# Reordering of the FFN key product on the tensor engine (columns 0 and 1 interleaved, row-maxima rounds and maxima transpose moved) and of the matching relu and mix steps on the vector engine

A Trainium2 kernel in raw Bass, reviewed for correctness before it was run.

## The reference

~~~python
import numpy as np
import jax
import jax.numpy as jnp
def _softmax(x, axis=-1):
    return jax.nn.softmax(x, axis=axis)
def _gelu(x):
    return jax.nn.gelu(x, approximate=True)
def _silu(x):
    return jax.nn.silu(x)
def _sigmoid(x):
    return jax.nn.sigmoid(x)
def _layernorm(x, axis=-1, eps=1e-05):
    m = jnp.mean(x, axis=axis, keepdims=True)
    v = jnp.var(x, axis=axis, keepdims=True)
    return (x - m) / jnp.sqrt(v + eps)
def _scatter_add(tgt, idx, src, axis=0):
    return tgt.at[idx].add(src)
def _segment_sum(src, seg, n):
    return jax.ops.segment_sum(src, seg, n)
kernel_name = 'mk_flamingo_gated_d1_seqx_r2_40905b'
def setup_inputs(seed: int=0):
    np.random.seed(seed)
    _w = jnp.asarray
    def _rec_inputs():
        import jax
        import jax.numpy as jnp
        _rk = jax.random.key(seed)
        x = -0.0002928 + 1 * jax.random.normal(jax.random.fold_in(_rk, 1), (4, 2048, 512), jnp.float32)
        _lenS = 2048 - jax.random.randint(jax.random.fold_in(_rk, 7), (4,), 0, max(1, 2048 // 4) + 1, jnp.int32)
        _lenS2 = 154 - jax.random.randint(jax.random.fold_in(_rk, 8), (4,), 0, max(1, 154 // 4) + 1, jnp.int32)
        _ctx_1024P = jax.random.normal(jax.random.fold_in(_rk, 11), (4, 16, 512), jnp.float32)
        _ctx_1024c = jax.random.dirichlet(jax.random.fold_in(_rk, 511), 0.3 * jnp.ones((16,), jnp.float32), (4, 154))
        _ctx_1024t = jnp.einsum('bsk,bkd->bsd', _ctx_1024c, _ctx_1024P)
        _ctx_1024t = _ctx_1024t * jax.lax.rsqrt(jnp.mean(jnp.square(_ctx_1024t)) + 1e-12) * 0.953939
        ctx_1024 = 4.13588e-05 + 0.999923 * (_ctx_1024t + 0.3 * jax.random.normal(jax.random.fold_in(_rk, 611), (4, 154, 512), jnp.float32))
        _g = jax.random.normal(jax.random.fold_in(_rk, 9001), (2, 1), jnp.float32)
        _g = jnp.sign(_g) * jnp.maximum(jnp.abs(_g), 1.0) + (_g == 0) * 1.0
        g_xattn = _g[0]
        g_ffn = _g[1]
        return (x, ctx_1024, g_xattn, g_ffn)
    x, ctx_1024, g_xattn, g_ffn = _rec_inputs()
    def _L0_xattn_setup():
        import jax, jax.numpy as jnp
        import numpy as np
        D_MODEL = 512
        N_HEADS = 16
        D_HEAD = D_MODEL // N_HEADS
        key = jax.random.key(seed)
        ks = jax.random.split(key, 6)
        query = jax.random.normal(ks[0], (2, 1024, D_MODEL), dtype=jnp.float32)
        context = jax.random.normal(ks[1], (2, 2048, D_MODEL), dtype=jnp.float32)
        s = 1.0 / np.sqrt(D_MODEL)
        Wq = jax.random.normal(ks[2], (D_MODEL, D_MODEL), dtype=jnp.float32) * s
        Wk = jax.random.normal(ks[3], (D_MODEL, D_MODEL), dtype=jnp.float32) * s
        Wv = jax.random.normal(ks[4], (D_MODEL, D_MODEL), dtype=jnp.float32) * s
        Wo = jax.random.normal(ks[5], (D_MODEL, D_MODEL), dtype=jnp.float32) * s
        return {'query': query, 'context': context, 'Wq': Wq, 'Wk': Wk, 'Wv': Wv, 'Wo': Wo}
    _L0_xattn_all = _L0_xattn_setup()
    _L0_xattn_in = {k: v for k, v in _L0_xattn_all.items() if k in ('Wq', 'Wk', 'Wv', 'Wo')}
    del _L0_xattn_all
    def _L0_ffn_setup():
        import jax, jax.numpy as jnp
        import numpy as np
        DIM = 512
        def _reference_tuple_inner(x, W_r, W_k, W_v, mu_r, mu_k):
            B, T, C = x.shape
            x_prev = jnp.concatenate([jnp.zeros((B, 1, C), x.dtype), x[:, :-1, :]], axis=1)
            xr = mu_r * x + (1.0 - mu_r) * x_prev
            xk = mu_k * x + (1.0 - mu_k) * x_prev
            r = jax.nn.sigmoid(jnp.einsum('btc,dc->btd', xr, W_r))
            k = jnp.einsum('btc,dc->btd', xk, W_k)
            k_act = jnp.square(jax.nn.relu(k))
            out = r * jnp.einsum('btc,dc->btd', k_act, W_v)
            new_state = x[:, -1, :]
            return (out, new_state)
        key = jax.random.key(seed)
        ks = jax.random.split(key, 6)
        B, T, C = (8, 1024, DIM)
        x = jax.random.normal(ks[0], (B, T, C), dtype=jnp.float32)
        s = 1.0 / np.sqrt(C)
        W_r = jax.random.uniform(ks[1], (C, C), jnp.float32, -s, s)
        W_k = jax.random.uniform(ks[2], (C, C), jnp.float32, -s, s)
        W_v = jax.random.uniform(ks[3], (C, C), jnp.float32, -s, s)
        mu_r = jax.random.uniform(ks[4], (C,), jnp.float32)
        mu_k = jax.random.uniform(ks[5], (C,), jnp.float32)
        return {'x': x, 'W_r': W_r, 'W_k': W_k, 'W_v': W_v, 'mu_r': mu_r, 'mu_k': mu_k}
    _L0_ffn_all = _L0_ffn_setup()
    _L0_ffn_in = {k: v for k, v in _L0_ffn_all.items() if k in ('W_r', 'W_k', 'W_v', 'mu_r', 'mu_k')}
    del _L0_ffn_all
    return {'x': x, 'ctx_1024': ctx_1024, 'g_xattn': g_xattn, 'g_ffn': g_ffn, 'L0_xattn_Wq': _L0_xattn_in['Wq'], 'L0_xattn_Wk': _L0_xattn_in['Wk'], 'L0_xattn_Wv': _L0_xattn_in['Wv'], 'L0_xattn_Wo': _L0_xattn_in['Wo'], 'L0_ffn_W_r': _L0_ffn_in['W_r'], 'L0_ffn_W_k': _L0_ffn_in['W_k'], 'L0_ffn_W_v': _L0_ffn_in['W_v'], 'L0_ffn_mu_r': _L0_ffn_in['mu_r'], 'L0_ffn_mu_k': _L0_ffn_in['mu_k']}
def reference(x, ctx_1024, g_xattn, g_ffn, L0_xattn_Wq, L0_xattn_Wk, L0_xattn_Wv, L0_xattn_Wo, L0_ffn_W_r, L0_ffn_W_k, L0_ffn_W_v, L0_ffn_mu_r, L0_ffn_mu_k):
    import jax
    import jax.numpy as jnp
    def _L0_xattn_ref(query, context, Wq, Wk, Wv, Wo):
        import jax, jax.numpy as jnp
        import numpy as np
        D_MODEL = 512
        N_HEADS = 16
        D_HEAD = D_MODEL // N_HEADS
        B, T_q, D = query.shape
        T_c = context.shape[1]
        Q = (query @ Wq.T).reshape(B, T_q, N_HEADS, D_HEAD)
        K = (context @ Wk.T).reshape(B, T_c, N_HEADS, D_HEAD)
        V = (context @ Wv.T).reshape(B, T_c, N_HEADS, D_HEAD)
        scale = jnp.sqrt(jnp.asarray(D_HEAD, dtype=query.dtype))
        scores = jnp.einsum('bqhd,bkhd->bhqk', Q, K) / scale
        attn = jax.nn.softmax(scores, axis=-1)
        out = jnp.einsum('bhqk,bkhd->bqhd', attn, V).reshape(B, T_q, D)
        return out @ Wo.T
    def _L0_ffn_ref(x, W_r, W_k, W_v, mu_r, mu_k):
        import jax, jax.numpy as jnp
        import numpy as np
        DIM = 512
        def _reference_tuple_inner(x, W_r, W_k, W_v, mu_r, mu_k):
            B, T, C = x.shape
            x_prev = jnp.concatenate([jnp.zeros((B, 1, C), x.dtype), x[:, :-1, :]], axis=1)
            xr = mu_r * x + (1.0 - mu_r) * x_prev
            xk = mu_k * x + (1.0 - mu_k) * x_prev
            r = jax.nn.sigmoid(jnp.einsum('btc,dc->btd', xr, W_r))
            k = jnp.einsum('btc,dc->btd', xk, W_k)
            k_act = jnp.square(jax.nn.relu(k))
            out = r * jnp.einsum('btc,dc->btd', k_act, W_v)
            new_state = x[:, -1, :]
            return (out, new_state)
        return _reference_tuple_inner(x, W_r, W_k, W_v, mu_r, mu_k)[0]
    x = x + jnp.tanh(g_xattn[0]) * _L0_xattn_ref(_layernorm(x, axis=-1), ctx_1024, L0_xattn_Wq, L0_xattn_Wk, L0_xattn_Wv, L0_xattn_Wo)
    x = x + jnp.tanh(g_ffn[0]) * _L0_ffn_ref(_layernorm(x, axis=-1), L0_ffn_W_r, L0_ffn_W_k, L0_ffn_W_v, L0_ffn_mu_r, L0_ffn_mu_k)
    return x
_drawn_inputs = setup_inputs
def setup_inputs(seed=0):
    import zlib
    import numpy as np
    out = dict(_drawn_inputs(seed))
    spreads = {}
    factors = {'L0_ffn_W_r': 3.328, 'L0_ffn_mu_r': 7.489}
    for name, (base, spread) in spreads.items():
        noise = np.random.default_rng([zlib.crc32(name.encode()), seed]).standard_normal(out[name].shape)
        drawn = base * np.exp(spread * noise) if base else spread * noise
        out[name] = jnp.asarray(drawn.astype(out[name].dtype))
    for name, factor in factors.items():
        out[name] = (out[name] * factor).astype(out[name].dtype)
    return out
~~~

## The kernel before

This version passed the check below.

Parts that the change does not touch are left out, as marked.

~~~python
from contextlib import ExitStack
import concourse.bass as bass
from concourse import mybir
F32 = mybir.dt.float32
F32R = mybir.dt.float32r
F16 = mybir.dt.float16
ALU = mybir.AluOpType
ACT = mybir.ActivationFunctionType
AX = mybir.AxisListType
HI, LO = 0, 1
PRODUCTS = ((HI, HI), (HI, LO), (LO, HI))
def flamingo_block(nc, x, ctx_tokens, g_xattn, g_ffn, Wq, Wk, Wv, Wo, W_r, W_k, W_v, mu_r, mu_k, out):
    B, T, D = x.shape
    S = ctx_tokens.shape[1]
    H = 16
    DH = D // H
    P = 128
    C = D // P
    G = H // 4
    N = 512
    TT = N // P
    BLOCKS = B * T // N
    PER_BATCH = T // N
    TAIL = 32
    OVER = P + TAIL - S
    SCALE = float(DH) ** -0.5
    EPS = 1e-5
# ... lines 28 to 30 left out
    k_scratch = nc.dram_tensor("k_scratch", [B, P, 2, G, P], F32, kind="Internal").ap()
    kt_scratch = nc.dram_tensor("kt_scratch", [P, 2, G, B * TAIL], F32, kind="Internal").ap()
    v_scratch = nc.dram_tensor("v_scratch", [B, P, 2, D], F16, kind="Internal").ap()
    vt_scratch = nc.dram_tensor("vt_scratch", [B, TAIL, 2, D], F16, kind="Internal").ap()
    with ExitStack() as ctx:
        def sb(name, shape, dt):
            return ctx.enter_context(nc.sbuf_tensor(name, shape, dt))
        def psum(name):
            return ctx.enter_context(nc.psum_tensor(name, [P, 512], F32))
        def sem(name):
            return ctx.enter_context(nc.semaphore(name))
# ... lines 42 to 44 left out
        with nc.sbuf_tensor("x2_before", [P, C * N - 2 * C], F32), nc.sbuf_tensor("x2", [P, C, N + 1], F32) as x2:
# ... lines 46 to 137 left out
        SCORE_UNITS = G * 5
        score_bank = [s_bank[n % 4] for _ in range(G) for n in range(5)]
        ROUNDS = [[(g, t) for t in range(3)] for g in range(3)] + [[(g, 3) for g in range(3)], [(3, t) for t in range(3)], [(3, 3)]]
        MAX_UNITS = 4 * len(ROUNDS)
# ... lines 142 to 146 left out
        K_BANK = [g_bank[n] for n in (0, 1, 0, 1)]
        R_BANK = [g_bank[n] for n in (0, 1, 0, 1)]
        V_BANK = {True: [g_bank[n] for n in (0, 1, 0, 0)], False: [g_bank[n] for n in (0, 1, 0, 1)]}
        WO_BANK = {True: [g_bank[n] for n in (0, 1, 0, 1)], False: [g_bank[n] for n in (0, 1, 0, 1)]}
        Q_BANK = {True: [g_bank[n] for n in (1, 0, 1, 1)], False: [g_bank[n] for n in (1, 0, 1, 0)]}
        K_LOADS, V_LOADS = 7, 5
# ... lines 153 to 156 left out
        EARLY_UNITS, ALL_UNITS = C * len(early), C * len(weights)
# ... lines 158 to 171 left out
        TILES, COLUMN = (1, 2, 2), (0, 2 * P, 0)
        FIRST_TILE, FIRST_UNIT = (0, 1, 3), (0, G + 1, 2 * G + 3)
        KV_UNITS = 3 * G + 5
# ... lines 175 to 182 left out
        def _(sp):
# ... lines 184 to 238 left out
            for col, g in enumerate((g_xattn, g_ffn)):
                sp.dma_start(gate[:, col:col + 1], g.rearrange("(a n) -> a n", a=1).to_broadcast([P, 1])).then_inc(small_loaded, 16)
            for n, m in enumerate((mu_r, mu_k)):
                sp.dma_start(mu[:, n, :], m.rearrange("(c p) -> p c", p=P), allow_slow_non_contiguous=True).then_inc(small_loaded, 16)
            for t in range(TT):
# ... lines 244 to 258 left out
            def step(i, ffn, pre):
# ... lines 260 to 292 left out
                keep_x1(i)
            step(0, False, True)
            with sp.Fori(1, BLOCKS - 1) as i:
                step(i, True, True)
            step(BLOCKS - 1, True, False)
            for t in range(TT):
                store_out(BLOCKS - 1, t)
            for t in range(TT):
                sp.wait_ge(out_stored[t], 16 * BLOCKS)
        @block.gpsimd
        def _(pool):
            done = [0]
            def link(ins):
                done[0] += 1
                ins.then_inc(chain["pool"], 1)
                pool.wait_ge(chain["pool"], done[0])
            link(nc.gpsimd.memset(ident[:, :], 0.0))
# ... lines 310 to 330 left out
            pool.wait_ge(ident_ready, 1)
            link(nc.gpsimd.memset(flag[:, 0:BLOCKS:PER_BATCH], 0.0))
            link(nc.gpsimd.memset(carry[:, :], 0.0))
            link(nc.gpsimd.memset(mm[:, :, :], 0.0))
# ... lines 335 to 348 left out
            def difference(i, c):
                if c == 0:
                    pool.wait_ge(x2_ready, i * TT + TT)
                    pool.wait_ge(x2_first, i + 1)
                elif c == 1:
                    pool.wait_ge(attn_hi, (i + 1) * G)
                nc.gpsimd.tensor_tensor(diff[c], x2[:, c, 1:N + 1], x2[:, c, 0:N], ALU.subtract).then_inc(diff_ready, 1)
# ... lines 356 to 358 left out
            def k2_square(i, c):
                pool.wait_ge(relu_ready, i * C + c + 1)
                nc.gpsimd.tensor_tensor(k2[c % 2], k2[c % 2], k2[c % 2], ALU.mult).then_inc(k2_ready, 1)
            def k2_low(i, c):
                pool.wait_ge(k2_hi, i * C + c + 1)
                nc.gpsimd.tensor_tensor(buf1[:, LO, c, :], k2[c % 2], buf1[:, HI, c, :].bitcast(F32), ALU.subtract).then_inc(k2_lo, 1)
            def attn_low(i, g):
                pool.wait_ge(attn_hi, i * G + g + 1)
                nc.gpsimd.tensor_tensor(buf3[:, LO, g, :], attn32, buf3[:, HI, g, :].bitcast(F32), ALU.subtract).then_inc(attn_lo, 1)
            def output(i, t):
                if t == TT - 1:
# ... lines 370 to 382 left out
            def step(i, ffn, pre):
# ... lines 384 to 406 left out
                if ffn:
                    output(i - 1, TT - 1)
            step(0, False, True)
            with pool.Fori(1, BLOCKS - 1) as i:
                step(i, True, True)
            step(BLOCKS - 1, True, False)
            k2_parts(BLOCKS - 1)
            for t in range(TT):
                output(BLOCKS - 1, t)
        @block.scalar
        def _(act):
# ... lines 418 to 428 left out
            def ctx_high(item):
                for m in range(TILES[item]):
                    col = COLUMN[item] + P * m
                    act.wait_ge(ctx_transposed, FIRST_TILE[item] + m + 1)
                    if item == 2:
                        act.wait_ge(kv_done, G + 1)
                    high(buf3[:, HI, :, col:col + P], ctx_bank[m][:, :].rearrange("p (c n) -> p c n", c=C), ctx_hi)
            def keys_high(item):
                width = P * TILES[item]
# ... lines 438 to 475 left out
            def norm2(i, t, pre):
                if t >= 2:
                    act.wait_ge(x2_done, i * TT + t - 1)
                elif pre:
                    act.wait_ge(xT_done, (i + 1) * TT + t + 1)
                act.wait_ge(norm_ready[1], i * TT + t + 1)
# ... lines 482 to 519 left out
            def attn_high(i, g):
                act.wait_ge(attn32_ready, i * G + g + 1)
                high(buf3[:, HI, g, :], attn32, attn_hi)
            def x2_copy(i, t):
                act.wait_ge(x2_done, i * TT + t + 1)
# ... lines 525 to 532 left out
            def xk_high(i, c):
                mix_high(i, buf3, c, xk_bank, xk_mixed, xk_hi)
            def mT_copy(i):
                act.wait_ge(mT_done, i + 1)
# ... lines 537 to 542 left out
            for g in range(G):
                q_split(0, g, False)
            def step(i, ffn, pre):
                if not ffn:
                    for u in late_units(0):
                        weight_high(u)
# ... lines 549 to 570 left out
                for g in range(1, G):
                    exps(i, g, 0)
                    exps(i, g, 1)
                    attn_high(i, g - 1)
                    if pre and g == 3:
                        xT_high(i + 1, 0)
                    exps(i, g, 2)
# ... lines 578 to 587 left out
                if pre:
                    for t in range(1, TT):
                        xT_high(i + 1, t)
                if not ffn:
                    for u in late_units(1 + G):
                        weight_high(u)
# ... lines 594 to 607 left out
                xk_high(i, 3)
            step(0, False, True)
            with act.Fori(1, BLOCKS - 1) as i:
                step(i, True, True)
            step(BLOCKS - 1, True, False)
            for c in range(C):
                xr_high(BLOCKS - 1, c)
            for c in range(C):
                k2_high(BLOCKS - 1, c)
            for t in range(TT):
                tanh_r(BLOCKS - 1, t)
        @block.vector
        def _(dve):
# ... lines 621 to 624 left out
            def weight_low(units):
                for u in units:
                    dve.wait_ge(w_hi, u + 1)
                    wT, cols = weights[u // C][1], slice(P * (u % C), P * (u % C) + P)
                    src = w_bank(u)[:, :].rearrange("p (c n) -> p c n", c=C)
                    if u // C in gate_of:
                        nc.vector.scalar_tensor_tensor(wT[:, LO, :, cols], src, gate_of[u // C], wT[:, HI, :, cols].bitcast(F32),
                                                       ALU.mult, ALU.subtract).then_inc(w_lo, 1)
                    else:
                        low(wT[:, LO, :, cols], src, wT[:, HI, :, cols], w_lo)
            def ctx_low(item):
                for m in range(TILES[item]):
                    cols = slice(COLUMN[item] + P * m, COLUMN[item] + P * m + P)
                    dve.wait_ge(ctx_hi, FIRST_TILE[item] + m + 1)
                    low(buf3[:, LO, :, cols], ctx_bank[m][:, :].rearrange("p (c n) -> p c n", c=C), buf3[:, HI, :, cols], ctx_lo)
            def keys_low(item):
                cols = slice(COLUMN[item], COLUMN[item] + P * TILES[item])
                for g in range(G):
                    u = FIRST_UNIT[item] + g
                    dve.wait_ge(kv_hi, u + 1)
                    low(buf4[:, LO, g, cols], s_bank[u % 3][:, 0:P * TILES[item]], buf4[:, HI, g, cols], kv_lo)
            def values_low(item):
                for m in range(TILES[item]):
# ... lines 648 to 680 left out
            dve.wait_ge(gates_ready, 1)
            nc.vector.tensor_scalar(gate[:, 2:3], gate_tanh[:, 0:1], 1.0, None, ALU.mult).then_inc(dve_small, 1)
            nc.vector.tensor_scalar(gate[:, 3:4], gate_tanh[:, 1:2], 0.5, None, ALU.mult).then_inc(dve_small, 1)
            dve.wait_ge(dve_small, 3)
            dve.wait_ge(consts_ready, 1)
            dve.wait_ge(small_loaded, 64)
            def xT_low(i, t):
                dve.wait_ge(xT_hi, i * TT + t + 1)
                cols = slice(P * t, P * t + P)
                src = xT_bank[t][:, :].rearrange("p (c n) -> p c n", c=C)
                nc.vector.tensor_tensor(xnT[:, LO, :, cols], src, xnT[:, HI, :, cols].bitcast(F32), ALU.subtract).then_inc(xT_lo, 1)
            def reduce_max(i, r, heads=range(4)):
                (g, t), pairs = ROUNDS[r][0], len(ROUNDS[r])
                for j in heads:
                    if r == j == 0:
# ... lines 696 to 698 left out
                    column = TAIL * j + g
                    maxima = mm[:, t:t + pairs, column] if ROUNDS[r][-1][1] > t else mm[:, t, column:column + pairs]
                    nc.vector.reduce_max(maxima, scores, AX.X).then_inc(reduced, 1)
            def p_low(i, g, n):
                dve.wait_ge(p_full, i * SCORE_UNITS + 5 * g + n + 1)
                nc.vector.tensor_tensor(pq[:, n, LO, :], score_bank[5 * g + n][:, :], pq[:, n, HI, :], ALU.subtract).then_inc(p_lo, 1)
            def attend(i, g):
# ... lines 706 to 714 left out
                dve.wait_ge(recip_ready, n)
                nc.vector.transpose(attn32, recip[:, :, None].to_broadcast([P, N // 32, 32])).then_inc(recip_spread, 1)
                dve.wait_ge(recip_spread, n)
                nc.vector.tensor_tensor(attn32, o_bank[:, :], attn32, ALU.mult).then_inc(attn32_ready, 1)
            def k_relu(i, c):
                dve.wait_ge(k_done, i * C + c + 1)
                if c >= 2:
                    dve.wait_ge(k2_lo, i * C + c - 1)
                else:
                    later(dve, k2_lo, i * C)
                nc.vector.tensor_scalar(k2[c % 2], K_BANK[c][:, :], 0.0, None, ALU.max).then_inc(relu_ready, 1)
            def gated(i, t, loop):
                dve.wait_ge(th_ready, i * TT + t + 1)
                dve.wait_ge(v_done, i * TT + t + 1)
                nc.vector.scalar_tensor_tensor(th[t % 2], th[t % 2], 1.0, V_BANK[loop][t][:, :], ALU.add, ALU.mult).then_inc(u_ready, 1)
            def residual(i, t, pre):
                dve.wait_ge(x1_loaded[t], 16 * (i + 1))
                dve.wait_ge(wo_done, i * TT + t + 1)
                nc.vector.tensor_tensor(x1[:, t, :], WO_BANK[pre][t][:, :], x1[:, t, :], ALU.add).then_inc(x1_ready, 1)
                dve.wait_ge(x1_ready, i * TT + t + 1)
                moments(1, i, t, x1[:, t, :])
            def keep_carry(i):
                dve.wait_ge(x2_ready, (i + 1) * TT)
                dve.wait_ge(x2_first, i + 1)
                nc.vector.tensor_copy(carry[:, :], x2[:, :, N]).then_inc(carry_ready, 1)
            def mix_k(i, c):
                dve.wait_ge(diff_ready, i * C + c + 1)
                if c >= 2:
                    dve.wait_ge(xk_lo, i * C + c - 1)
                nc.vector.scalar_tensor_tensor(xk_bank[c][:, :], diff[c], mu[:, 1, c:c + 1], x2[:, c, 0:N], ALU.mult, ALU.add).then_inc(xk_mixed, 1)
            def mix_r(i, c, queries=True):
                if c == 0:
                    dve.wait_ge(xk_lo, (i + 1) * C)
                elif c >= 2:
                    dve.wait_ge(xr_lo, i * C + c - 1)
                elif queries:
                    dve.wait_ge(mT_ready, i + 2)
                nc.vector.scalar_tensor_tensor(xr_bank[c][:, :], diff[c], mu[:, 0, c:c + 1], x2[:, c, 0:N], ALU.mult, ALU.add).then_inc(xr_mixed, 1)
            def mix_low(i, dst, c, src, hi_ready, lo_ready):
                dve.wait_ge(hi_ready, i * C + c + 1)
                low(dst[:, LO, c, :], src[c][:, :], dst[:, HI, c, :], lo_ready)
            def xr_low(i, c):
                if c < C - 1:
                    dve.wait_ge(xr_mixed, i * C + c + 2)
                mix_low(i, buf2, c, xr_bank, xr_hi, xr_lo)
            def xk_low(i, c):
                mix_low(i, buf3, c, xk_bank, xk_hi, xk_lo)
            for t in range(TT):
                xT_low(0, t)
            for r in range(4):
                reduce_max(0, r)
            def step(i, ffn, pre):
                reduce_max(i, 4)
                if ffn:
                    k_relu(i - 1, 0)
                else:
                    weight_low(late_units(0))
                reduce_max(i, 5)
                if ffn:
                    k_relu(i - 1, 1)
                    mix_r(i - 1, 1)
                    xr_low(i - 1, 0)
                    mix_r(i - 1, 2)
                    xr_low(i - 1, 1)
                p_low(i, 0, 0)
                if ffn:
                    mix_r(i - 1, 3)
                    xr_low(i - 1, 2)
                p_low(i, 0, 1)
                if ffn:
                    k_relu(i - 1, 2)
                    xr_low(i - 1, 3)
                p_low(i, 0, 2)
                p_low(i, 0, 3)
                if ffn:
                    k_relu(i - 1, 3)
                p_low(i, 0, 4)
                if not ffn:
                    weight_low(late_units(1))
                if pre:
                    moments1(i + 1, 0)
                    moments1(i + 1, 1)
                for g in range(1, G):
                    attend(i, g - 1)
                    p_low(i, g, 0)
                    p_low(i, g, 1)
                    if ffn and g == 2:
                        gated(i - 1, 1, pre)
                    if pre and g == 3:
                        xT_low(i + 1, 0)
                    p_low(i, g, 2)
                    p_low(i, g, 3)
                    p_low(i, g, 4)
                    if ffn and g != 2:
                        gated(i - 1, g - 1, pre)
                    if not ffn:
                        weight_low(late_units(1 + g))
                    if pre and g == 1:
                        moments1(i + 1, 2)
                        moments1(i + 1, 3)
                if pre:
                    for t in range(1, TT):
                        xT_low(i + 1, t)
                if not ffn:
                    weight_low(late_units(1 + G))
                attend(i, G - 1)
                if pre:
                    reduce_max(i + 1, 0)
                    reduce_max(i + 1, 1)
                    reduce_max(i + 1, 2)
                elif ffn:
                    gated(i - 1, TT - 1, pre)
                residual(i, 0, pre)
# ... lines 828 to 833 left out
                residual(i, 3, pre)
                if pre and ffn:
                    gated(i - 1, TT - 1, pre)
                mix_k(i, 0)
# ... lines 838 to 845 left out
                mix_r(i, 0)
            step(0, False, True)
            with dve.Fori(1, BLOCKS - 1) as i:
                step(i, True, True)
            step(BLOCKS - 1, True, False)
            last = BLOCKS - 1
            mix_r(last, 1, False)
            xr_low(last, 0)
            mix_r(last, 2)
# ... lines 855 to 858 left out
            for c in range(C):
                k_relu(last, c)
            for t in range(TT):
                gated(last, t, False)
        @block.tensor
        def _(pe):
            def product(dst, stationary, moving, chunks, before=None):
                for c in range(chunks):
                    if before:
                        before(c)
                    for n, (s, m) in enumerate(PRODUCTS):
                        ins = nc.tensor.matmul(dst, stationary(s, c), moving(m, c), start=(c, n) == (0, 0),
                                               stop=(c, n) == (chunks - 1, len(PRODUCTS) - 1))
                return ins
            def transposed(dst, tiles):
                for n, tile in enumerate(tiles):
                    ins = nc.tensor.transpose(dst[:, P * n:P * n + P], tile, ident[:, :])
                return ins
            def cols(n):
                return slice(P * n, P * n + P)
            def rows(j):
                return slice(DH * j, DH * j + DH)
            def weights_transposed(units):
                for u in units:
                    pe.wait_ge(nat_loaded[nat_place(u)], 16 * nat_loads(u))
                    if EARLY_UNITS <= u < EARLY_UNITS + 2:
                        pe.wait_ge(q_copied, G)
                    elif u >= 2:
                        pe.wait_ge(w_lo, u - 1)
                    transposed(w_bank(u), [nat(u)[:, cols(c)] for c in range(C)]).then_inc(w_transposed, 1)
            def ctx_transposes(item):
                pe.wait_ge(ctx_loaded, 16 * (B, B + 2, B + 4)[item])
                later(pe, ctx_lo, FIRST_TILE[item])
                for m in range(TILES[item]):
                    transposed(ctx_bank[m], [ctx_nat[:, m, cols(c)] for c in range(C)]).then_inc(ctx_transposed, 1)
            def keys(item):
                first, width = COLUMN[item], P * TILES[item]
                pe.wait_ge(ctx_lo, FIRST_TILE[item] + TILES[item])
                for g in range(G):
                    u = FIRST_UNIT[item] + g
                    later(pe, kv_lo, u - 2)
                    product(s_bank[u % 3][:, 0:width], lambda s, c: buf1[:, s, c, cols(g)],
                            lambda m, c: buf3[:, m, c, first:first + width], C).then_inc(kv_done, 1)
            def context_values(item):
                for m in range(TILES[item]):
                    u, tokens = FIRST_UNIT[item] + G + m, slice(COLUMN[item] + P * m, COLUMN[item] + P * m + P)
                    pe.wait_ge(kv_lo, u - 2)
                    product(s_bank[u % 3][:, :], lambda s, c: buf3[:, s, c, tokens], lambda m, c: buf2[:, m, c, :],
                            C).then_inc(kv_done, 1)
            pe.wait_ge(ident_ready, 1)
# ... lines 909 to 920 left out
            def xT(i, t, loop):
                pe.wait_ge(xn1_ready, i * TT + t + 1)
                if loop and t == 0:
                    pe.wait_ge(attn32_ready, i * G - 1)
                elif loop:
                    pe.wait_ge(p_lo, i * SCORE_UNITS - 4 + t)
                transposed(xT_bank[t], [xa[:, t, cols(c)] for c in range(C)]).then_inc(xT_done, 1)
            def maxima(i, r):
                if r == 0:
                    pe.wait_ge(k_loaded, 16 * K_LOADS * (i + 1))
# ... lines 931 to 934 left out
                pe.wait_ge(q_hi, i * G + ROUNDS[r][-1][0] + 1)
                for n, (g, t) in enumerate(ROUNDS[r]):
                    for j in range(4):
                        ins = nc.tensor.matmul(s_bank[j][:, S * n:S * n + S], buf4[rows(j), HI, g, cols(t)], k_all[rows(j), g, :],
                                               start=True, stop=True)
                        if n == len(ROUNDS[r]) - 1:
                            ins.then_inc(max_done, 1)
            def query(i, g, loop, before=None):
                if not loop:
                    later(pe, q_copied, g - 1)
                product(Q_BANK[loop][g][:, :], lambda s, c: WqT[:, s, c, cols(g)], lambda m, c: xnT[:, m, c, :], C,
                        before).then_inc(q_done, 1)
            def maxima_transposed(i):
                pe.wait_ge(reduced, (i + 1) * MAX_UNITS)
                later(pe, x2_ready, i * TT - 1)
                transposed(mT_bank, [mm[:, t, :] for t in range(TT)]).then_inc(mT_done, 1)
            def head_scores(i, g):
                if g:
                    pe.wait_ge(p_lo, i * SCORE_UNITS + 5 * g)
                pe.wait_ge(q_lo, i * G + g + 1)
                for k, (s, q) in enumerate(PRODUCTS):
                    for j in range(4):
                        keys = k_all[rows(j), g, 0:P] if s == HI else k_low[rows(j), g, :]
                        nc.tensor.matmul(s_bank[j][:, :], keys, buf4[rows(j), q, g, :], start=k == 0, stop=False)
                if g == 0:
                    pe.wait_ge(mT_ready, i + 1)
                for j in range(4):
                    nc.tensor.matmul(s_bank[j][:, :], negsel[rows(j), g, DH * j:DH * j + 1].to_broadcast([DH, P]), mT[rows(j), :],
                                     start=False, stop=True).then_inc(scores_done, 1)
            def tail_scores(i, g):
                pe.wait_ge(p_lo, i * SCORE_UNITS + 5 * g + 1)
                for k, (s, q) in enumerate(PRODUCTS):
                    nc.tensor.matmul(s_bank[0][:, :], k_tail[:, s, g, :, :].rearrange("p j s -> p (j s)"), buf4[:, q, g, :],
                                     start=k == 0, stop=False)
                nc.tensor.matmul(s_bank[0][:, :], negsel[:, g, :], mT[:, :], start=False, stop=True).then_inc(scores_done, 1)
            def values(i, g, pre):
                pe.wait_ge(p_lo, i * SCORE_UNITS + 5 * g + 5)
                later(pe, attn32_ready, i * G + g)
                if g == 0:
                    pe.wait_ge(v_loaded, 16 * V_LOADS * (i + 1))
                    later(pe, x2_ready, i * TT)
                elif g == G - 1 and pre:
                    pe.wait_ge(xT_lo, (i + 1) * TT + 1)
                for n in range(2):
                    for k, (s, q) in enumerate(PRODUCTS):
                        for j in range(4):
                            v = v_main[:, s, DH * (4 * g + j):DH * (4 * g + j + 1)] if n == 0 else v_tail[:, s, g, j, :]
                            nc.tensor.matmul(o_bank[rows(j), :], v, pq[:, 4 if n else j, q, :],
                                             start=(n, k) == (0, 0), stop=(n, k) == (1, 2))
                for n in range(2):
                    for q in (HI, LO):
                        for j in range(4):
                            one = ones_main[:, :] if n == 0 else ones_tail[:, j, :]
                            ins = nc.tensor.matmul(d_bank[rows(j), :], one, pq[:, 4 if n else j, q, :],
                                                   start=(n, q) == (0, HI), stop=(n, q) == (1, LO))
                ins.then_inc(av_done, 1)
            def project(i, t, pre, before=None):
                def whole(c):
                    if before:
                        before(c)
                    if t == 0:
                        pe.wait_ge(attn_lo, i * G + c + 1)
                if t >= 2:
                    pe.wait_ge(x1_ready, i * TT + t - 1)
                elif pre:
                    pe.wait_ge(q_copied, (i + 1) * G + t + 2)
                else:
                    pe.wait_ge(u_ready, i * TT + t - 1)
                product(WO_BANK[pre][t][:, :], lambda s, c: buf3[:, s, c, cols(t)], lambda m, c: WoT[:, m, c, :], C, whole).then_inc(wo_done, 1)
            def x2_transposed(i, t):
                pe.wait_ge(xn2_ready, i * TT + t + 1)
                if t < 2:
                    pe.wait_ge(attn32_ready, (i + 1) * G)
                else:
                    pe.wait_ge(x2_ready, i * TT + t - 1)
                transposed(x2_bank[t], [xn2[t % 2][:, cols(c)] for c in range(C)]).then_inc(x2_done, 1)
            def ffn_k(i, c, queries=True, before=None):
                if c >= 2:
                    pe.wait_ge(relu_ready, i * C + c - 1)
                elif c == 1 and queries:
                    pe.wait_ge(q_copied, (i + 1) * G + 4)
                for e in range(C):
                    if before:
                        before(e)
                    pe.wait_ge(xk_lo, i * C + e + 1)
                    for n, (s, m) in enumerate(PRODUCTS):
                        ins = nc.tensor.matmul(K_BANK[c][:, :], WkT2[:, s, e, cols(c)], buf3[:, m, e, :],
                                               start=(e, n) == (0, 0), stop=(e, n) == (C - 1, len(PRODUCTS) - 1))
                ins.then_inc(k_done, 1)
            def ffn_r(i, t):
                if t < 2:
                    pe.wait_ge(relu_ready, i * C + t + 3)
                else:
                    pe.wait_ge(u_ready, i * TT + t - 1)
                if t == 0:
                    pe.wait_ge(xr_lo, (i + 1) * C)
                product(R_BANK[t][:, :], lambda s, c: buf2[:, s, c, cols(t)], lambda m, c: WrT[:, m, c, :], C).then_inc(r_done, 1)
            def ffn_v(i, t, loop, before=None):
                if t == 0:
                    pe.wait_ge(k2_lo, (i + 1) * C)
                if t == TT - 1 and loop:
                    pe.wait_ge(x1_ready, (i + 1) * TT + 3)
                else:
                    pe.wait_ge(th_ready, i * TT + t + 1)
                product(V_BANK[loop][t][:, :], lambda s, c: buf1[:, s, c, cols(t)], lambda m, c: WvT2[:, m, c, :], C,
                        before).then_inc(v_done, 1)
            def at(chunk, what):
                return lambda c: what() if c == chunk else None
            pe.wait_ge(kv_lo, KV_UNITS)
            pe.wait_ge(w_lo, EARLY_UNITS)
            for t in range(TT):
                xT(0, t, False)
            pe.wait_ge(xT_lo, TT)
            query(0, 0, False)
            query(0, 1, False, at(1, lambda: maxima(0, 0)))
            query(0, 2, False, at(1, lambda: maxima(0, 1)))
            query(0, 3, False, at(1, lambda: maxima(0, 2)))
            maxima(0, 3)
            def step(i, ffn, pre):
                if ffn:
                    ffn_k(i - 1, 0, before=at(2, lambda: maxima(i, 4)))
                    ffn_k(i - 1, 1, before=at(1, lambda: maxima(i, 5)))
                    maxima_transposed(i)
                    ffn_k(i - 1, 2, before=at(2, lambda: head_scores(i, 0)))
                else:
                    maxima(i, 4)
                    weights_transposed(late_units(0))
                    maxima(i, 5)
                    maxima_transposed(i)
                    head_scores(i, 0)
                tail_scores(i, 0)
                if ffn:
                    ffn_k(i - 1, 3)
                    ffn_r(i - 1, 0)
                else:
                    weights_transposed(late_units(1))
                values(i, 0, pre)
                head_scores(i, 1)
                if ffn:
                    ffn_r(i - 1, 1)
                tail_scores(i, 1)
                if ffn:
                    ffn_v(i - 1, 0, pre)
                else:
                    weights_transposed(late_units(2))
                values(i, 1, pre)
                head_scores(i, 2)
                if ffn:
                    ffn_v(i - 1, 1, pre)
                tail_scores(i, 2)
                if ffn:
                    ffn_r(i - 1, 2)
                else:
                    weights_transposed(late_units(3))
                values(i, 2, pre)
                head_scores(i, 3)
                if ffn:
                    ffn_r(i - 1, 3)
                if pre:
                    xT(i + 1, 0, True)
                tail_scores(i, 3)
                if ffn:
                    ffn_v(i - 1, 2, pre)
                else:
                    weights_transposed(late_units(4))
                if pre:
                    for t in range(1, TT):
                        xT(i + 1, t, True)
                values(i, 3, pre)
                if not ffn:
                    weights_transposed(late_units(5))
                    pe.wait_ge(w_lo, ALL_UNITS)
                if pre:
                    pe.wait_ge(xT_lo, (i + 2) * TT)
                    if ffn:
                        pe.wait_ge(th_ready, i * TT)
                    query(i + 1, 0, True)
                    if ffn:
                        pe.wait_ge(u_ready, i * TT - 1)
                    query(i + 1, 1, True, at(2, lambda: maxima(i + 1, 0)))
                    pe.wait_ge(q_copied, (i + 1) * G + 1)
                    query(i + 1, 2, True, at(3, lambda: maxima(i + 1, 1)))
                    project(i, 0, pre, at(3, lambda: maxima(i + 1, 2)))
                    project(i, 1, pre)
                    project(i, 2, pre, at(0, lambda: maxima(i + 1, 3)))
                    x2_transposed(i, 0)
                    project(i, 3, pre)
                    x2_transposed(i, 1)
                    if ffn:
                        ffn_v(i - 1, 3, pre, at(2, lambda: x2_transposed(i, 2)))
                    else:
                        x2_transposed(i, 2)
                    pe.wait_ge(x1_ready, i * TT + 4)
                    query(i + 1, 3, True, at(2, lambda: x2_transposed(i, 3)))
                    if ffn:
                        pe.wait_ge(u_ready, i * TT)
                else:
                    ffn_v(i - 1, 3, pre)
                    for t in range(TT):
                        project(i, t, pre)
                    for t in range(TT):
                        x2_transposed(i, t)
            step(0, False, True)
            with pe.Fori(1, BLOCKS - 1) as i:
                step(i, True, True)
            step(BLOCKS - 1, True, False)
            pe.wait_ge(x1_ready, BLOCKS * TT)
            for c in range(C):
                ffn_k(BLOCKS - 1, c, queries=False)
            for t in (0, 1):
                ffn_r(BLOCKS - 1, t)
            for t in (0, 1):
                ffn_v(BLOCKS - 1, t, False)
            for t in (2, 3):
                ffn_r(BLOCKS - 1, t)
            for t in (2, 3):
                ffn_v(BLOCKS - 1, t, False)
NAMES = ("x", "ctx_1024", "g_xattn", "g_ffn", "L0_xattn_Wq", "L0_xattn_Wk", "L0_xattn_Wv", "L0_xattn_Wo",
         "L0_ffn_W_r", "L0_ffn_W_k", "L0_ffn_W_v", "L0_ffn_mu_r", "L0_ffn_mu_k")
def kernel(**inputs):
    import numpy as np
    import concourse.bacc as bacc
    from concourse.bass_utils import run_bass_kernel_spmd
    nc = bacc.Bacc("TRN2", target_bir_lowering=False, num_devices=1, dynamic_dma_scratch_size=1024)
    arrays, args = {}, []
    for name in NAMES:
        a = np.ascontiguousarray(inputs[name])
        arrays[f"in_{name}"] = a
        args.append(nc.dram_tensor(f"in_{name}", a.shape, mybir.dt.from_np(a.dtype), kind="ExternalInput").ap())
    out = nc.dram_tensor("out_0", arrays["in_x"].shape, F32, kind="ExternalOutput").ap()
    flamingo_block(nc, *args, out)
    return run_bass_kernel_spmd(nc, [arrays], core_ids=[0]).results[0]["out_0"]
~~~

## The change

The FFN key product now computes output columns 0 and 1 together, so each mixed chunk feeds six matmuls as soon as `xk_lo` announces it. The last two maxima rounds sit before chunks 1 and 3, and the transpose of the maxima sits inside column 2, so the tensor engine has work while the vector engine reduces. On the vector engine the two first relus move behind `mix_r(i - 1, 1)` and `xr_low(i - 1, 0)`. This lets `reduce_max(i, 5)` start without waiting for a finished key column.

~~~diff
--- before.py
+++ after.py
@@ -764,17 +764,16 @@
             for r in range(4):
                 reduce_max(0, r)
             def step(i, ffn, pre):
                 reduce_max(i, 4)
-                if ffn:
-                    k_relu(i - 1, 0)
-                else:
+                if not ffn:
                     weight_low(late_units(0))
                 reduce_max(i, 5)
                 if ffn:
-                    k_relu(i - 1, 1)
                     mix_r(i - 1, 1)
                     xr_low(i - 1, 0)
+                    k_relu(i - 1, 0)
+                    k_relu(i - 1, 1)
                     mix_r(i - 1, 2)
                     xr_low(i - 1, 1)
                 p_low(i, 0, 0)
                 if ffn:
@@ -1007,21 +1006,23 @@
                     pe.wait_ge(attn32_ready, (i + 1) * G)
                 else:
                     pe.wait_ge(x2_ready, i * TT + t - 1)
                 transposed(x2_bank[t], [xn2[t % 2][:, cols(c)] for c in range(C)]).then_inc(x2_done, 1)
-            def ffn_k(i, c, queries=True, before=None):
-                if c >= 2:
-                    pe.wait_ge(relu_ready, i * C + c - 1)
-                elif c == 1 and queries:
+            def ffn_k(i, columns, queries=True, before=None):
+                if columns != (0, 1):
+                    pe.wait_ge(relu_ready, i * C + columns[0] - 1)
+                elif queries:
                     pe.wait_ge(q_copied, (i + 1) * G + 4)
                 for e in range(C):
                     if before:
                         before(e)
                     pe.wait_ge(xk_lo, i * C + e + 1)
-                    for n, (s, m) in enumerate(PRODUCTS):
-                        ins = nc.tensor.matmul(K_BANK[c][:, :], WkT2[:, s, e, cols(c)], buf3[:, m, e, :],
-                                               start=(e, n) == (0, 0), stop=(e, n) == (C - 1, len(PRODUCTS) - 1))
-                ins.then_inc(k_done, 1)
+                    for c in columns:
+                        for n, (s, m) in enumerate(PRODUCTS):
+                            ins = nc.tensor.matmul(K_BANK[c][:, :], WkT2[:, s, e, cols(c)], buf3[:, m, e, :],
+                                                   start=(e, n) == (0, 0), stop=(e, n) == (C - 1, len(PRODUCTS) - 1))
+                        if e == C - 1:
+                            ins.then_inc(k_done, 1)
             def ffn_r(i, t):
                 if t < 2:
                     pe.wait_ge(relu_ready, i * C + t + 3)
                 else:
@@ -1051,21 +1052,20 @@
             query(0, 3, False, at(1, lambda: maxima(0, 2)))
             maxima(0, 3)
             def step(i, ffn, pre):
                 if ffn:
-                    ffn_k(i - 1, 0, before=at(2, lambda: maxima(i, 4)))
-                    ffn_k(i - 1, 1, before=at(1, lambda: maxima(i, 5)))
-                    maxima_transposed(i)
-                    ffn_k(i - 1, 2, before=at(2, lambda: head_scores(i, 0)))
+                    ffn_k(i - 1, (0, 1), before=lambda e: maxima(i, {1: 4, 3: 5}[e]) if e % 2 else None)
+                    ffn_k(i - 1, (2,), before=at(2, lambda: maxima_transposed(i)))
+                    head_scores(i, 0)
                 else:
                     maxima(i, 4)
                     weights_transposed(late_units(0))
                     maxima(i, 5)
                     maxima_transposed(i)
                     head_scores(i, 0)
                 tail_scores(i, 0)
                 if ffn:
-                    ffn_k(i - 1, 3)
+                    ffn_k(i - 1, (3,))
                     ffn_r(i - 1, 0)
                 else:
                     weights_transposed(late_units(1))
                 values(i, 0, pre)
@@ -1138,10 +1138,11 @@
             with pe.Fori(1, BLOCKS - 1) as i:
                 step(i, True, True)
             step(BLOCKS - 1, True, False)
             pe.wait_ge(x1_ready, BLOCKS * TT)
-            for c in range(C):
-                ffn_k(BLOCKS - 1, c, queries=False)
+            ffn_k(BLOCKS - 1, (0, 1), queries=False)
+            ffn_k(BLOCKS - 1, (2,))
+            ffn_k(BLOCKS - 1, (3,))
             for t in (0, 1):
                 ffn_r(BLOCKS - 1, t)
             for t in (0, 1):
                 ffn_v(BLOCKS - 1, t, False)
~~~

## The check

The check is the build for the chip, then a run in the instruction-level simulator with its race detector on. The run must end, and the outputs must be finite and agree with the reference within bounds. The ways it can end:

A. it passes
B. a data race: two accesses to the same memory (SBUF, PSUM or DRAM) that nothing orders, a PSUM bank conflict among them
C. a semaphore race: a wait that different increments can meet, or an increment or clear that is not ordered with a wait and can change what the wait sees
D. deadlock or hang: instructions wait on each other for ever, whether the build finds the cycle, the simulator stops, or the run times out
E. NaN or inf turns up in an output or on the way
F. wrong values: finite, but they differ from the reference by more than the check allows
G. a read of memory that was never written or still holds another tile's data, or an access out of bounds
H. the build refuses the kernel: no space, an operand or instruction that the hardware rules do not allow, or a check of the builder such as low-precision accumulation
I. the chip stops the program with an error

## The review, before the run

The main risk is a circular wait, because two in-order streams were both reordered. Data races come second.

**PE against DVE, first loop trip (i = 1, so the FFN index is 0, C = 4).**
- After step 0, `relu_ready` is 0, because step 0 runs without `ffn` and only `k_relu` increments it. `mT_done` and `mT_ready` are 1, from block 0.
- PE runs `ffn_k(0, (0, 1))`. It waits for `q_copied` >= 8, which comes from the queries of block 1, already issued. The chunks wait for `xk_lo` 1 to 4. DVE finished these in step 0, since its closing `mix_r(0, 0)` waits for `xk_lo` >= 4.
- `maxima(1, 4)` before chunk 1 and `maxima(1, 5)` before chunk 3 pair with `reduce_max(1, 4)` and `reduce_max(1, 5)`. These are now adjacent on DVE, with nothing between them that needs PE. `k_done` reaches 2.
- PE enters `ffn_k(0, (2,), before=at(2, lambda: maxima_transposed(i)))`. Its first statement is `pe.wait_ge(relu_ready, i * C + columns[0] - 1)`, which is `relu_ready` >= 1. That needs `k_relu(0, 0)`.
- DVE, after `reduce_max(1, 5)`, reaches `mix_r(0, 1)` before either relu. With c == 1 and the default `queries=True` it runs `dve.wait_ge(mT_ready, i + 2)`, which is `mT_ready` >= 2.
- `mT_ready` 2 is block 1's copy, the same value that `head_scores(1, 0)` waits for. `mT_copy(1)` on ACT begins with `act.wait_ge(mT_done, i + 1)`, so it needs `mT_done` >= 2. The only increment is in `maxima_transposed(1)`.
- `maxima_transposed(1)` is issued before chunk 2 of column 2, behind the `relu_ready` wait.

The cycle closes. PE waits for `k_relu(0, 0)`. DVE holds that behind `mix_r(0, 1)`, which waits for ACT's `mT_copy(1)`. ACT waits for PE's `maxima_transposed(1)`. Neither PE nor DVE can skip a wait in its stream.

The old code had no such cycle. `k_relu(i - 1, 0)` and `k_relu(i - 1, 1)` preceded `mix_r(i - 1, 1)`, and PE issued `maxima_transposed(i)` before `ffn_k(i - 1, 2, ...)`. Restoring either order would break the cycle. The `mT_ready` wait cannot simply be dropped, because it appears to guard the reuse of the transpose's bank as `xr_bank[1]`.

**Places found safe.**
- PSUM groups: columns 0 and 1 accumulate in `g_bank[0]` and `g_bank[1]`, so two open groups do not share a bank. Start and stop fall on the right (e, n) for each.
- Earlier contents of `g_bank[0]`: the step ends with `pe.wait_ge(u_ready, i * TT)`, or in step 0 had already waited for `x1_ready` >= 4. `g_bank[1]` last held query 3 and is covered by the `q_copied` wait.
- `k_done` is incremented at the last chunk in the order column 0, column 1. This matches `k_relu`'s waits.
- Column 2 overwrites `g_bank[0]` only after relu 0. Column 3 waits for `relu_ready` + 2.
- `before=lambda e: maxima(i, {1: 4, 3: 5}[e]) if e % 2 else None` indexes the dict only at 1 and 3.
- Final tail: `mix_r(last, 1, False)` drops the `mT_ready` wait, so the cycle is absent there.
- Shapes, dtypes, operands and numerics are unchanged. Each bank keeps its accumulation order.

Nothing on the path before the stall looks unordered, so the stall should be the first report. The left-out lines could save it only through a second increment of `relu_ready` or an early one of `mT_ready`. The latter would break `head_scores`' own wait.

The place that deserves the least trust is the pair `ffn_k(i - 1, (2,), before=at(2, lambda: maxima_transposed(i)))` and `mix_r(i - 1, 1)` ahead of `k_relu(i - 1, 0)`.

Chances: A 2%, B 2%, C 1%, D 93%, E 0%, F 1%, G 0%, H 1%, I 0%.

Forecast: D.

## The result

The version deadlocked.

~~~text
DeadlockException: Deadlock detected!
simulate(): machine quiescent with 10 timeline(s) still parked — deadlock:
  core 0 I-1096: parked on SemWait { wait: SyncWait { sync_type: semaphore, id: 167, ant_name: Some("mT_done"), wait_mode: sem_ge_reg, wait_value: None, wait_reg: Some("Activation_tmp_1093") }, receive_overhead_ns: 8 }
  core 0 I-1098: parked on DeviceAcquire { device: Engine { engine: Activation, component: WAIT_STAGE }, role: OTHER, parts: DeviceParts { mask: 65535, mode: 0 } }
  core 0 I-1100: parked on DeviceAcquire { device: Engine { engine: Activation, component: WAIT_STAGE }, role: OTHER, parts: DeviceParts { mask: 65535, mode: 0 } }
  core 0 I-1958: parked on SemWait { wait: SyncWait { sync_type: semaphore, id: 168, ant_name: Some("mT_ready"), wait_mode: sem_ge_reg, wait_value: None, wait_reg: Some("DVE_tmp_1955") }, receive_overhead_ns: 7 }
  core 0 I-3657: parked on SemWait { wait: SyncWait { sync_type: semaphore, id: 194, ant_name: Some("relu_ready"), wait_mode: sem_ge_reg, wait_value: None, wait_reg: Some("PE_tmp_3594") }, receive_overhead_ns: 12 }
  core 0 I-5072: parked on SemWait { wait: SyncWait { sync_type: semaphore, id: 189, ant_name: Some("xr_mixed"), wait_mode: sem_ge_reg, wait_value: None, wait_reg: Some("SP_tmp_199") }, receive_overhead_ns: 0 }
  core 0 I-5101: parked on DeviceAcquire { device: Engine { engine: DVE, component: WAIT_STAGE }, role: OTHER, parts: DeviceParts { mask: 65535, mode: 0 } }
  core 0 I-531: parked on SemWait { wait: SyncWait { sync_type: semaphore, id: 194, ant_name: Some("relu_ready"), wait_mode: sem_ge_reg, wait_value: None, wait_reg: Some("Pool_tmp_528") }, receive_overhead_ns: 35 }
  core 0 I-533: parked on DeviceAcquire { device: Engine { engine: Pool, component: WAIT_STAGE }, role: OTHER, parts: DeviceParts { mask: 65535, mode: 0 } }
  core 0 I-535: parked on DeviceAcquire { device: Engine { engine: Pool, component: WAIT_STAGE }, role: OTHER, parts: DeviceParts { mask: 65535, mode: 0 } }
  Core 0: DVE waits for ACT, ACT waits for PE, PE waits for DVE.
  The program has branches, so an instruction said to be still to come may never run.
  Core 0: DVE is stuck at I-1958 (TensorScalarPtr, kernel.py:752): mT_ready (Sem168) is 1 and must be >= 2. ACT I-1096 (Activation, kernel.py:419) would add 1, but ACT is stuck at it; 1 more instruction would add to it.
  Core 0: ACT is stuck at I-1096 (Activation, kernel.py:419): mT_done (Sem167) is 1 and must be >= 2. PE I-3676 (Matmult, kernel.py:874) would add 1, but comes 12 instructions after I-3657, where PE is stuck; 1 more instruction would add to it.
[cut]
~~~

## The repair

A later version passed the same check. Against the failing version:

~~~diff
--- before.py
+++ after.py
@@ -763,22 +763,22 @@
                 xT_low(0, t)
             for r in range(4):
                 reduce_max(0, r)
             def step(i, ffn, pre):
                 reduce_max(i, 4)
                 if not ffn:
                     weight_low(late_units(0))
                 reduce_max(i, 5)
                 if ffn:
+                    k_relu(i - 1, 0)
+                    k_relu(i - 1, 1)
                     mix_r(i - 1, 1)
                     xr_low(i - 1, 0)
-                    k_relu(i - 1, 0)
-                    k_relu(i - 1, 1)
                     mix_r(i - 1, 2)
                     xr_low(i - 1, 1)
                 p_low(i, 0, 0)
                 if ffn:
                     mix_r(i - 1, 3)
                     xr_low(i - 1, 2)
                 p_low(i, 0, 1)
                 if ffn:
                     k_relu(i - 1, 2)
~~~

## Why

**The fault.** The change moved two things that depend on each other, on two in-order streams.

PE stream, with i = 1 (first trip of the loop):
1. `ffn_k(0, (0, 1))` runs to its end, with `maxima(1, 4)` and `maxima(1, 5)` inside it. It raises `k_done` to 2.
2. `ffn_k(0, (2,))` begins with `pe.wait_ge(relu_ready, i * C + columns[0] - 1)`, which is `relu_ready` >= 1.
3. Only later, before chunk 2 of that column, comes `maxima_transposed(1)`, which raises `mT_done` to 2.

DVE stream, same trip:
1. `reduce_max(1, 4)`, then `reduce_max(1, 5)`.
2. `mix_r(0, 1)`, whose `dve.wait_ge(mT_ready, i + 2)` asks for 2.
3. `xr_low(0, 0)`, then `k_relu(0, 0)`, the first increment of `relu_ready`. Step 0 runs without `ffn`, so nothing raised it earlier.

ACT runs `mT_copy(1)`, which starts with `act.wait_ge(mT_done, i + 1)`, again 2.

So DVE's wait stands before `k_relu(0, 0)`, and PE's wait stands before `maxima_transposed(1)`. PE waits for DVE's relu, DVE waits for ACT's copy, and ACT waits for PE's transpose.

**The message.** It says the same: "DVE waits for ACT, ACT waits for PE, PE waits for DVE."
- `mT_ready` "is 1 and must be >= 2", at kernel.py:752. Counting lines in the failing version, that is the `scalar_tensor_tensor` in `mix_r`.
- `mT_done` "is 1 and must be >= 2". The needed values of 2 fix the trip at i = 1.
- The increment of `mT_done` "comes 12 instructions after I-3657, where PE is stuck", and I-3657 is parked on `relu_ready`. Line 874 is the transpose in `transposed`.

The other parked entries are not links of the three-engine cycle. Pool waits for `relu_ready`, as `k2_square` does. SP waits for `xr_mixed`, on a line left out above.

**The repair.** It moves `k_relu(i - 1, 0)` and `k_relu(i - 1, 1)` ahead of `mix_r(i - 1, 1)`.
- The relus need `k_done` 1 and 2, which PE raises before its `relu_ready` wait.
- PE then passes that wait. `maxima_transposed(1)` needs `reduced`, complete after `reduce_max(1, 5)`, and block 0's `x2_ready`, which `difference(0, 0)` already waited for in step 0, so it can issue.
- `mT_done` and then `mT_ready` reach 2, and `mix_r(0, 1)` proceeds.

This is a cure: one edge of the cycle is gone, and no wait was weakened or dropped. The same order serves the later trips and the separate copy `step(BLOCKS - 1, True, False)`.

**What the repair keeps.** The repaired version keeps the paired columns of `ffn_k`, the maxima rounds placed at chunks 1 and 3, the transpose inside column 2 and the tail calls, and it passes. It also keeps both relus behind `reduce_max(i, 5)`. By the code, the transpose's new place was needed to close the cycle, so it is half of the fault, but it is harmless with the relus first.

**Not settled.** Issuing `maxima_transposed(i)` before `ffn_k(i - 1, (2,), ...)` while leaving the failing DVE order should also open the cycle; not run. The cut message does not show the value of `relu_ready`; that it is 0 comes from the code.

## On a chip

The chip would hang as well, because PE, DVE and ACT each sit at a semaphore wait that no instruction able to run can meet. This rests on the code and on the Trainium skill's "Debugging Trainium Hangs", which names an unsatisfiable set of semaphore waits among the usual causes of kernel hangs.

## The review in hindsight

The review forecast D and named the cycle that the tool printed. The deciding step was to look up the default argument: "With c == 1 and the default `queries=True` it runs `dve.wait_ge(mT_ready, i + 2)`". It then placed the increment that takes `mT_done` to 2 "behind the `relu_ready` wait". Writing the two streams side by side with i = 1 gave the same needed values, 2 and 2, as the message.

Its list of safe places is in keeping with the repair, which keeps all of the changed PE code and passes.

One sentence is only half tested: "Restoring either order would break the cycle." Only the vector-engine side has been run: the repair puts both relus ahead of `mix_r(i - 1, 1)` again, with both behind `reduce_max(i, 5)`. Restoring the PE side alone was not run.

## What to carry to other kernels

When work is moved on two engines in one change, list for each stream the waits and the increments in their new order, and follow every wait whose place relative to the moved work has changed to the instruction that meets it. An increment must not sit behind a wait that depends, through any third engine, on that same increment. Waits hidden in helpers count too: here a default argument, `queries=True`, turned a mixing step into a wait for another engine's copy. Run this at least for the first loop trip that takes the changed code, with real semaphore values.
